# A change to a kernel

A Trainium2 kernel in raw Bass. Each change is traced through the code before it is run; then its result is given, and at the end why.

## The inputs

The reference program's inputs, by name, type and shape:

~~~text
x: float32 [4, 512, 128]
ctx_1024: float32 [4, 32, 128]
L0_attn_gate_w: float32 [128, 1, 7]
L0_attn_gate_b: float32 [128]
L0_attn_cand_w: float32 [128, 1, 7]
L0_attn_cand_b: float32 [128]
L0_attn_log_decay: float32 [128]
L0_attn_out_w: float32 [128, 128]
L0_attn_out_b: float32 [128]
L0_attn_norm_w: float32 [128]
L0_xattn_ln1_g: float32 [128]
L0_xattn_ln1_b: float32 [128]
L0_xattn_ln2_g: float32 [128]
L0_xattn_ln2_b: float32 [128]
L0_xattn_Wq: float32 [128, 1024]
L0_xattn_Wkv: float32 [128, 2048]
L0_xattn_Wo: float32 [1024, 128]
L0_ffn_Wq: float32 [128, 128]
L0_ffn_bq: float32 [128]
L0_ffn_Wk: float32 [128, 128]
L0_ffn_bk: float32 [128]
L0_ffn_Wv: float32 [128, 128]
L0_ffn_bv: float32 [128]
L0_ffn_Wo: float32 [128, 128]
L0_ffn_bo: float32 [128]
L0_ffn_router_w: float32 [128, 1]
L0_ffn_router_b: float32 [1]
L0_ffn_W1: float32 [4, 128, 512]
L0_ffn_b1: float32 [4, 512]
L0_ffn_W2: float32 [4, 512, 128]
L0_ffn_b2: float32 [4, 128]
L0_ffn_ln1_g: float32 [128]
L0_ffn_ln1_b: float32 [128]
L0_ffn_ln2_g: float32 [128]
L0_ffn_ln2_b: float32 [128]
L1_attn_norm1_w: float32 [128]
L1_attn_norm2_w: float32 [128]
L1_attn_conv_w: float32 [128, 4]
L1_attn_conv_b: float32 [128]
L1_attn_wq: float32 [128, 128]
L1_attn_wk: float32 [128, 128]
L1_attn_wv: float32 [128, 128]
L1_attn_wb: float32 [128, 16]
L1_attn_wa: float32 [128, 16]
L1_attn_wo: float32 [128, 128]
L1_attn_wg: float32 [128, 345]
L1_attn_wu: float32 [128, 345]
L1_attn_wd: float32 [345, 128]
L1_xattn_Wq: float32 [128, 128]
L1_xattn_bq: float32 [128]
L1_xattn_Wk: float32 [128, 128]
L1_xattn_bk: float32 [128]
L1_xattn_Wv: float32 [128, 128]
L1_xattn_bv: float32 [128]
L1_xattn_Wo: float32 [128, 128]
L1_xattn_bo: float32 [128]
L1_ffn_ln1_w: float32 [128]
L1_ffn_ln2_w: float32 [128]
L1_ffn_wqkv: float32 [192, 128]
L1_ffn_wo: float32 [128, 128]
L1_ffn_gate_w: float32 [8, 128]
L1_ffn_w13: float32 [8, 512, 128]
L1_ffn_w2: float32 [8, 128, 256]
~~~

## The kernel

This version passes the check below. Parts that the changes do not touch are left out, as marked.

~~~python
from contextlib import ExitStack
import numpy as np
import concourse.bass as bass
from concourse import mybir
ALU = mybir.AluOpType
ACT = mybir.ActivationFunctionType
AX = mybir.AxisListType
F32 = mybir.dt.float32
I32 = mybir.dt.int32
BF16 = mybir.dt.bfloat16
B, T, D = 4, 512, 128
H, HD = 16, 8
XH, XD = 16, 64
S = 32
# ... lines 15 to 22 left out
PV_AT = 7
# ... lines 24 to 32 left out
QK_AT = (1, 3)
VEC = {}
for _n, _w in (("gate_w", 7), ("cand_w", 7), ("gate_b", 1), ("cand_b", 1), ("log_decay", 1), ("out_b", 1),
               ("norm_w", 1), ("x_ln1_g", 1), ("x_ln1_b", 1), ("x_ln2_g", 1), ("x_ln2_b", 1), ("f_bq", 1),
# ... lines 37 to 54 stand in the diff
def program(nc, xT, ctxT, vecs, groups, out, stages=6):
    ctx = ExitStack()
    with ctx:
        def sb(name, cols, dt=F32):
            return ctx.enter_context(nc.sbuf_tensor(name, [128, cols], dt))
        sem_of = {}
        def sem(name):
            if name not in sem_of:
                sem_of[name] = ctx.enter_context(nc.semaphore(name))
            return sem_of[name]
        vec = sb("vec", NVEC)
        x_cur = sb("x_cur", B * T).rearrange("p (b t) -> p b t", b=B)
        x_aux = sb("x_aux", B * T).rearrange("p (b t) -> p b t", b=B)
        cent = sb("cent", B * T).rearrange("p (b t) -> p b t", b=B)
# ... lines 69 to 71 left out
        stat = sb("stat", 64)
# ... lines 73 to 78 left out
        wt = {}
        for g, cols in GROUPS.items():
            at = 0
            for n, w in cols:
# ... lines 83 to 89 stand in the diff
            c = VEC[name][0] + i
            return vec[:, c:c + n]
        class Carve:
            def __init__(self):
# ... lines 94 to 99 left out
        ident, ones = wt["ident"], wt["ones"]
        class Norm:
# ... lines 102 to 108 left out
            def tmp(self, buf, n):
                _, _, w, slot = self.chunks[n]
                return buf[:, slot, 0:w]
            def pe(self, e):
                def mean(n):
                    src, _, w, slot = self.chunks[n]
# ... lines 115 to 118 left out
                def var(n):
                    src, _, w, slot = self.chunks[n]
# ... lines 121 to 124 left out
                             stop=True).then_inc(sem("norm_var"), 1)
# ... lines 126 to 135 left out
                    e.wait_ge(sem("norm_var"), self.first + n + 1)
                    e.activation(self.tmp(dev, n), ps[:, 4 + slot, 0:w], ACT.Ln,
                                 bias=v(self.eps)).then_inc(sem("norm_ln"), 1)
                    e.wait_ge(sem("norm_ln"), self.first + n + 1)
# ... lines 140 to 143 left out
            def dve_squares(self, e):
                for n, (src, dst, w, slot) in enumerate(self.chunks):
                    c = src
                    if self.mean:
                        c = self.tmp(cent, n)
                        e.wait_ge(sem("norm_mean"), self.first_mean + n + 1)
                        e.tensor_tensor(c, src, ps[:, slot, 0:w], ALU.subtract).then_inc(sem("norm_cent"), 1)
# ... lines 151 to 156 left out
            def dve_scale(self, e):
                for n, (src, dst, w, slot) in enumerate(self.chunks):
                    c = self.tmp(cent, n) if self.mean else src
                    e.wait_ge(sem("norm_dev"), self.first + n + 1)
                    if self.gain is None:
                        e.tensor_tensor(dst, c, self.tmp(dev, n), ALU.mult).then_inc(sem("norm_done"), 1)
# ... lines 163 to 172 left out
            def done(self, n):
# ... lines 174 to 185 left out
        def counted(name, base=0, step=1):
            return [(sem(name), base + step * (b + 1)) for b in range(B)]
# ... lines 188 to 194 left out
        def link(e, ins):
            link_count[0] += 1
            ins.then_inc(sem("dve_link"), 1)
            e.wait_ge(sem("dve_link"), link_count[0])
# ... lines 199 to 211 left out
        def load_x(e):
# ... lines 213 to 215 left out
            e.dma_start(x_cur[:, :, :], xT).then_inc(sem("load_x"), 16)
# ... lines 217 to 261 left out
        def b1_pool(e):
            e.wait_ge(sem("load_vec"), 16)
            e.wait_ge(sem("load_wA"), 16)
            for k in range(TAPS):
                e.tensor_scalar(diag[:, k, :], ident, v("gate_w", k), 1.0, ALU.mult, ALU.mult).then_inc(sem("b1_diag"), 1)
        def b1_pe(e):
# ... lines 268 to 278 left out
            for b in range(B):
# ... lines 280 to 282 left out
                e.matmul(ps[:, b, :], wt["out_w"], hid[:, b, :], start=True, stop=True).then_inc(sem("b1_proj"), 1)
# ... lines 284 to 299 left out
        class Attn:
# ... lines 301 to 328 left out
            def keys(self, u):
                return (u % QB + 1) * 128 if self.causal else (KEYS if self.wide else T)
# ... lines 331 to 343 left out
                    e.wait_ge(sem("exp_done"), n - deep + 1)
# ... lines 345 to 356 left out
            def neg_max(self, e, b, u):
# ... lines 358 to 360 left out
                    e.wait_ge(sem("exp_done"), n - 3)
# ... lines 362 to 365 left out
                e.tensor_reduce(self.nm[:, u % 4:u % 4 + 1], self.s_view(u), AX.XY if self.wide else AX.X, ALU.max,
                                negate=True).then_inc(sem("max_done"), 1)
            def exp(self, e, b, u):
                n = self.base + b * UNITS + u
                e.wait_ge(sem("max_done"), n + 1)
# ... lines 371 to 376 left out
                             accum_out=self.sm[:, u % 4:u % 4 + 1]).then_inc(sem("exp_done"), 1)
            def normalise(self, e, b, u):
                n = self.base + b * UNITS + u
                e.wait_ge(sem("exp_done"), n + 1)
# ... lines 381 to 385 left out
            def transpose(self, e, b, u):
                n = self.base + b * UNITS + u
                e.wait_ge(sem("prob_done"), n + 1)
                if n >= 2:
                    e.wait_ge(sem("evacuated"), n - 1)
                for k in range((u % QB + 1) if self.causal else 4):
                    i = e.transpose(ps[:, 4 + u % 2, k * 128:k * 128 + 128], self.p[:, u % self.np, k * 128:k * 128 + 128],
                                    ident)
                i.then_inc(sem("transposed"), 1)
                if self.wide and u % QB == QB - 1:
                    if b * XH + u // QB >= 1:
                        e.wait_ge(sem("ctx_probs"), b * XH + u // QB)
                    for q in range(QB):
                        i = e.transpose(ps[0:S, 6, q * 128:q * 128 + 128],
                                        self.p[:, (u - QB + 1 + q) % self.np, T:KEYS], ident)
                    i.then_inc(sem("ctx_turned"), 1)
# ... lines 402 to 412 left out
            def pv(self, e, b, g, parts=range(4)):
# ... lines 414 to 416 left out
                if parts[0] == 0:
                    e.wait_ge(sem("evacuated"), self.base + b * UNITS + (h0 + per) * QB)
# ... lines 419 to 421 left out
                    elif self.pv0 + b * (H // per) + g >= 1:
                        e.wait_ge(sem("pv_read"), self.pr0 + b * (H // per) + g)
# ... lines 424 to 434 left out
        if stages >= 2:
# ... lines 436 to 454 left out
            at7 = {u: n_ + 1 for n_, u in enumerate(uses7)}
# ... lines 456 to 458 left out
            def b2_pe(e):
                def b7(use):
                    if at7[use] > 1:
                        e.wait_ge(sem("bank7_read"), at7[use] - 1)
                at.bank_wait = b7
                e.wait_ge(sem("load_wB"), 16)
                e.wait_ge(*n_ctx.done(0))
# ... lines 466 to 471 left out
                def proj(what, n_):
                    b, hp = n_ // 8, n_ % 8
                    if hp == 0:
                        e.wait_ge(*n_lat.done(b))
# ... lines 476 to 484 left out
                for b in range(B):
                    e.wait_ge(*n_lat.done(b))
                    for k in range(5):
                        src = x_aux[:, b, k * 128:k * 128 + 128] if k < 4 else ctx_ln[:, b * S:b * S + S]
                        m = 128 if k < 4 else S
                        for a in range(2):
# ... lines 491 to 493 left out
                            if b >= 1 and j % 10 < 2:
                                e.wait_ge(sem("evacuated"), at.base + b * UNITS)
# ... lines 496 to 514 left out
            def b2_act(e):
                e.wait_ge(sem("b2_zeros"), 1)
                for hp in range(8):
                    e.wait_ge(sem("ctx_k_proj"), hp + 1)
                    e.copy(at.kc[:, hp, :], ps[:, hp % 4, 0:B * S]).then_inc(sem("ctx_k_read"), 1)
                for b in range(B):
                    for k in range(5):
# ... lines 522 to 524 left out
                        for a in range(2):
                            j = b * 10 + 2 * k + a
                            e.wait_ge(sem("v_proj"), j + 1)
                            dst = at.vv[:, k, a * 512:a * 512 + 512] if k < 4 else at.vc[0:S, a * 512:a * 512 + 512]
                            e.copy(dst, ps[0:m, 4 + j % 2, :]).then_inc(sem("v_read"), 1)
# ... lines 530 to 534 left out
            def b2_dve(e):
                written, pvs = [0], [0]
                e.wait_ge(sem("b2_zeros"), 1)
                def qread(b, hp):
                    written[0] += 1
                    e.wait_ge(sem("bank7_written"), written[0])
# ... lines 541 to 546 left out
                def kread(b, hp):
                    written[0] += 1
                    e.wait_ge(sem("bank7_written"), written[0])
# ... lines 550 to 562 left out
                def total(b):
                    e.wait_ge(sem("b2_out"), b + 1)
                    e.tensor_tensor(x_aux[:, b, :], ps[:, 7, :], x_cur[:, b, :], ALU.add).then_inc(sem("bank7_read"), 1)
# ... lines 566 to 598 left out
            dve_steps.append(b2_dve)
            pool_steps.append(b2_pool)
            n = make_norm(batches(x_aux, x_cur), [(sem("bank7_read"), at7["out", b]) for b in range(B)])
            add_norm(n)
            final = n
# ... lines 604 to 613 stand in the diff
            q_pack, k_pack = packs
# ... lines 615 to 656 stand in the diff
                             stop=True).then_inc(written, 1)
                def pv(n_):
                    G, p = n_ // 4, n_ % 4
                    b = G // 4
                    e.wait_ge(exp_done, 4 * n_ + 4)
# ... lines 662 to 682 stand in the diff
                        i = e.matmul(ps[:, step % S1, 0:keys(u)], q_pack[pack][0:ROWS, h, q * 128:q * 128 + 128],
                                     k_pack[pack][0:ROWS, h, 0:keys(u)], start=True, stop=not causal,
                                     skip_group_check=True)
                        if causal:
# ... lines 687 to 694 stand in the diff
                            if G2 == 0:
                                e.wait_ge(ones_rows, 32 * (nth + 1))
                        if m >= S2:
                            e.wait_ge(exp_done, m - S2 + 1)
                        pack = (G2 // 4) % 2
                        q0 = k * 128 if causal else 0
                        i = e.matmul(ps[:, S1 + m % S2, q0:T], k_pack[pack][0:ROWS + 3, h, k * 128:k * 128 + 128],
                                     q_pack[pack][0:ROWS + 3, h, q0:T], start=True, stop=not causal,
                                     skip_group_check=True)
                        if causal:
# ... lines 705 to 731 stand in the diff
                        b = G // 4
                        e.wait_ge(b7_read, at7["v", b, 0] - 1)
                        for k in range(4):
# ... lines 735 to 779 stand in the diff
                        else:
                            e.wait_ge(s_, base + step)
                            if step == 1:
                                i = e.tensor_tensor(rest, x, part[:, 0, :], ALU.subtract)
                            elif step == 2:
                                i = e.tensor_copy(part[:, 1, :], rest)
                            else:
                                i = e.tensor_tensor(part[:, 2, :], rest, part[:, 1, :], ALU.subtract)
# ... lines 788 to 793 stand in the diff
                    link(e, e.tensor_copy(wt_bf[:, 128:256], wt["causal"]))
                def qk(b, j):
                    e.wait_ge(written, at7["qk", b, j])
                    if b and j == 0:
                        e.wait_ge(split_q, 4 * b)
                        e.wait_ge(split_k, 4 * b)
                    bank = ps[:, 7 if b else 4 + j, :]
                    if rope:
                        e.scalar_tensor_tensor(out=dev[:, j, :], in0=bank, scalar=SC if j < 2 else 1.0,
                                               in1=wt["sin" if j % 2 else "cos"], op0=ALU.mult,
                                               op1=ALU.mult).then_inc(b7_read, 1)
                        if j % 2:
                            e.wait_ge(b7_read, at7["qk", b, j])
                            e.tensor_tensor(dev[:, j - 1, :], dev[:, j - 1, :], dev[:, j, :],
                                            ALU.add).then_inc(qk_ready, 1)
                    else:
                        if j == 0:
                            i = e.tensor_scalar(dev[:, 0, :], bank, v("f_bq"), SC, ALU.add, ALU.mult)
                        else:
                            i = e.tensor_scalar(dev[:, 2, :], bank, v("f_bk"), None, ALU.add)
# ... lines 814 to 845 stand in the diff
                        b = G // 4
                        e.wait_ge(written, at7["v", b, 0])
                        e.wait_ge(vv_set, 3 * (nth + 1))
                        if b >= 2:
                            e.wait_ge(part_done, 16 * (b - 1))
                        out_v = vv[:, b % 2, :, :, 0:HD]
                        in_v = ps[:, 7, :].rearrange("p (k h d) -> p k h d", k=4, h=H)
                        if bias_v:
                            bias = wt[bias_v].rearrange("p (h d) -> p h d", h=H).unsqueeze(1).to_broadcast(
                                [128, 4, H, HD])
# ... lines 856 to 919 stand in the diff
            pool_steps.append(pool)
            sp_steps.append(sp)
            return [(b7_read, at7["out", b, 0]) for b in range(B)]
        if stages >= 3:
            b3_res = narrow(0, x_cur, [final.done(b) for b in range(B)], x_aux, "b3", "wC", "f_Wq", "f_Wk", "f_Wv", "f_Wo",
                            bias_v="f_bv")
# ... lines 926 to 934 left out
            def moe_pe(e):
                e.wait_ge(sem("load_wM0"), 16)
                def route(b):
                    e.wait_ge(*n3.done(b))
                    if b == 0:
                        e.wait_ge(*n3.done(3))
# ... lines 941 to 977 left out
            def moe_dve(e):
# ... lines 979 to 995 left out
                def total(b):
                    e.wait_ge(sem("moe_down"), (b + 1) * NI)
                    e.wait_ge(sem("masks"), b + 1)
                    link(e, e.tensor_tensor(x_aux[:, b, :], ps[:, 4 + b % 2, :], x_aux[:, b, :], ALU.add))
                    for ex in range(E0):
                        i = e.scalar_tensor_tensor(out=x_aux[:, b, :], in0=mask[:, b % 2, ex, :],
                                                   scalar=v("f_b2", ex), in1=x_aux[:, b, :], op0=ALU.mult, op1=ALU.add)
                        if ex < E0 - 1:
                            link(e, i)
                    i.then_inc(sem("b3_sum"), 1)
# ... lines 1006 to 1030 left out
        def gated(tag, per, rows, src, src_done, w_gate, w_up, w_down, act_r, weight=None, load=None, weight_ready=None,
                  extra=None):
            s_up, s_silu, s_prod, s_down = (sem(f"{tag}_{x}") for x in ("up", "silu", "prod", "down"))
# ... lines 1034 to 1071 left out
            def dve(e):
                for step in extra.get("dve_first", ()):
                    step(e)
                for b in range(B):
# ... lines 1076 to 1083 left out
                    extra["total"](e, b).then_inc(sem(tag + "_sum"), 1)
# ... lines 1085 to 1148 left out
                e.activation(alpha, ps[:, 0, :], ACT.Sigmoid, bias=v("four")).then_inc(sem("b4_act_read"), 1)
# ... lines 1150 to 1162 left out
                    e.activation(r, r, ACT.Ln, bias=v("eps6")).then_inc(sem("b4_ln"), 1)
# ... lines 1164 to 1382 left out
        if stages >= 5:
# ... lines 1384 to 1458 left out
            def b5_dve(e):
# ... lines 1460 to 1470 left out
                def heads(b):
# ... lines 1472 to 1476 left out
                def total(b):
                    e.wait_ge(sem("b5_out"), b + 1)
                    e.scalar_tensor_tensor(out=x_aux[:, b, :], in0=ps[:, 6 + b % 2, :], scalar=v("c_bo"),
                                           in1=x_cur[:, b, :], op0=ALU.add, op1=ALU.add).then_inc(sem("b5_sum"), 1)
                hs = lambda x: x.unsqueeze(2).to_broadcast([128, H, S])
                for n_ in range(N5 + 8):
                    if n_ < N5:
                        a = n_ % 4
                        score = ps[:, n_ % 2, :].rearrange("p (h s) -> p h s", h=H)
# ... lines 1486 to 1491 left out
                    if 1 <= n_ <= N5:
# ... lines 1493 to 1495 left out
                        e.reciprocal(st5[:, 2, a, :], st5[:, 1, a, :]).then_inc(sem("b5_recip"), 1)
# ... lines 1497 to 1514 left out
        if stages >= 6:
# ... lines 1516 to 1555 left out
            def r_wide(e, b, ex):
# ... lines 1557 to 1560 left out
                e.copy(wide_w[:, b % 2, ex, :], ps[:, 6 + ex % 2, :]).then_inc(sem("r_wide"), 1)
            def top2_a(e, b):
# ... lines 1563 to 1567 left out
                e.tensor_tensor(pr, lg, bc(r1[0]), ALU.subtract).then_inc(sem("r_shift"), 1)
# ... lines 1569 to 1659 left out
        def store(e):
            for b in range(B):
                e.wait_ge(*final.done(b))
                e.dma_start(out[:, b, :], x_cur[:, b, :]).then_inc(sem("stored"), 16)
# ... lines 1664 to 1667 left out
        def _(eng):
# ... lines 1669 to 1671 left out
        def _(eng):
# ... lines 1673 to 1675 left out
        def _(eng):
# ... lines 1677 to 1679 left out
        def _(eng):
            for step in dve_steps:
                step(eng)
        @block.gpsimd
        def _(eng):
            for step in pool_steps:
# ... lines 1686 to 1696 stand in the diff
def layouts(i):
    f = np.float32
    one = lambda a: np.asarray(a).reshape(-1, 1)
    vec = {
        "gate_w": i["L0_attn_gate_w"].reshape(D, 7), "cand_w": i["L0_attn_cand_w"].reshape(D, 7),
# ... lines 1702 to 1711 left out
        "norm1_w": one(i["L1_attn_norm1_w"]), "norm2_w": one(i["L1_attn_norm2_w"]),
        "conv_w": i["L1_attn_conv_w"], "conv_b": one(i["L1_attn_conv_b"]),
        "c_bq": one(i["L1_xattn_bq"]), "c_bk": one(i["L1_xattn_bk"]), "c_bv": one(i["L1_xattn_bv"]),
        "c_bo": one(i["L1_xattn_bo"]), "m_ln1_w": one(i["L1_ffn_ln1_w"]), "m_ln2_w": one(i["L1_ffn_ln2_w"]),
# ... lines 1716 to 1722 stand in the diff
        assert vec[n].shape == (128, w), (n, vec[n].shape)
    tr = np.transpose
    qkv = i["L1_ffn_wqkv"]
    group = np.repeat(np.arange(4), 4)
    mk = qkv[128:160].reshape(4, 8, 128)[group].reshape(128, 128)
    mv = qkv[160:192].reshape(4, 8, 128)[group].reshape(128, 128)
    swap = lambda w: w.reshape(16, 2, 4, 128)[:, ::-1].reshape(128, 128)
# ... lines 1730 to 1747 left out
    mats = {
        "out_w": tr(i["L0_attn_out_w"]), "ident": np.eye(128, dtype=f), "ones": np.full((128, 128), 1.0 / D, f),
        "Wq": i["L0_xattn_Wq"], "Wkv": i["L0_xattn_Wkv"],
# ... lines 1751 to 1757 stand in the diff
        "v_s": tr(i["L1_attn_wv"].reshape(128, 32, 4), (0, 2, 1)).reshape(128, 128),
        "b_s": np.repeat(i["L1_attn_wb"], 2, 1), "a_s": np.repeat(i["L1_attn_wa"], 2, 1),
        "o_s": o_s.reshape(128, 2048), "wg": i["L1_attn_wg"], "wu": i["L1_attn_wu"], "wd": wd.reshape(128, 384),
# ... lines 1761 to 1767 stand in the diff
    }
    arrays = {"xT": feature_major(i["x"]), "ctxT": feature_major(i["ctx_1024"]).reshape(128, B * S),
              "vecs": np.concatenate([vec[n] for n in VEC], 1)}
# ... lines 1771 to 1785 left out
~~~

## The check

Each version is built for the chip and then run in the instruction-level simulator with its race detector on. The run must end, and the outputs must be finite and agree with the reference within bounds. A version can fail by a data race, a semaphore race, a deadlock, NaN or inf, wrong values, a read of memory that it has not written, or a refusal by the build. The simulator fills memory that was never written with NaN and refuses most reads of bytes that still belong to an earlier tile. The race detector takes semaphore waits and drains, with what follows from them, as order. Queue order serves between TensorE's matmuls and transposes, except in the row-tile case below; on another engine it does not order a compute instruction's write after an earlier compute instruction's read, whatever the distance. It also counts as data races, when nothing orders them, two engines on one PSUM bank and 32-partition quadrant, reads included; two matmuls from different row tiles of one tiling mode into one bank and quadrant; and two Pool instructions in which different Q7 cores both read or both write the same 16 partitions, the cores being counted from each operand's start partition. A wait on an engine's compute instruction covers its earlier compute instructions. Most reads of SBUF or PSUM bytes last written under another tensor's name are refused, padding included.

## Change 1, to the kernel above

~~~diff
--- before.py
+++ after.py
@@ -37,18 +37,18 @@
                ("f_bk", 1), ("f_bo", 1), ("router_b", 1), ("f_b1", 16), ("f_b2", 4), ("f_ln1_g", 1),
                ("f_ln1_b", 1), ("f_ln2_g", 1), ("f_ln2_b", 1), ("norm1_w", 1), ("norm2_w", 1), ("conv_w", 4),
                ("conv_b", 1), ("c_bq", 1), ("c_bk", 1), ("c_bv", 1), ("c_bo", 1), ("m_ln1_w", 1), ("m_ln2_w", 1),
-               ("eps_attn", 1), ("eps5", 1), ("eps6", 1), ("four", 1), ("head_mask", 16), ("sum_pick", 4), ("tie_rank", 32)):
+               ("eps_attn", 1), ("eps5", 1), ("eps6", 1), ("four", 1), ("head_mask", 16), ("tie_rank", 32)):
     VEC[_n] = (sum(w for _, w in VEC.values()), _w)
 NVEC = sum(w for _, w in VEC.values())
 GROUPS = {
     "wA": (("out_w", 128), ("ident", 128), ("ones", 128)),
     "wB": (("Wq", 1024), ("Wkv", 2048), ("Wo", 1024)),
-    "wC": (("f_Wq", 128), ("f_Wk", 128), ("f_Wv", 128), ("f_bv", 128), ("f_Wo", 512), ("router", 128)),
+    "wC": (("f_Wq", 128), ("f_Wk", 128), ("f_Wv", 128), ("f_bv", 128), ("f_Wo", 128), ("router", 128)),
     "wM0": (("W1", 2048), ("W2", 2048)),
     "wD": (("q_s", 256), ("k_s", 256), ("v_s", 128), ("b_s", 32), ("a_s", 32), ("o_s", 2048), ("wg", FI),
            ("wu", FI), ("wd", 384)),
     "wE": (("c_Wq", 128), ("c_Wk", 128), ("c_Wv", 128), ("c_Wo", 128), ("v_mask", 512)),
-    "wF": (("m_q", 128), ("m_qr", 128), ("m_k", 128), ("m_kr", 128), ("m_v", 128), ("m_wo", 512), ("m_gate", 8),
+    "wF": (("m_q", 128), ("m_qr", 128), ("m_k", 128), ("m_kr", 128), ("m_v", 128), ("m_wo", 128), ("m_gate", 8),
            ("cos", 512), ("sin", 512), ("causal", 128), ("sel", 1024)),
     "wM1": (("w13", 4096), ("w2", 2048)),
 }
@@ -83,7 +83,7 @@
                 wt[n] = place[g][:, at:at + w]
                 at += w
         wt_bf = sb("wt_bf", 256, BF16)
-        arena_cols = 28160
+        arena_cols = 28928
         arena = sb("arena", arena_cols)
         ps = ctx.enter_context(nc.psum_tensor("ps", [128, 8, 512], F32))
         def v(name, i=0, n=1):
@@ -604,10 +604,12 @@
         def narrow(nth, src, src_ready, dst, tag, load, wq, wk, wv, wo, bias_v=None, rope=None):
             causal = rope is not None
             SC = HD ** -0.5
-            NG, LAG, STEPS = B * 4, 2, B * 4 + 3
+            NG, LAG = B * 4, 32
             S1, S2 = 3, 2
             ROWS = 9 * HD
             NQ = 4 if rope else 2
+            RAW_AT = LAG + PV_AT + 13
+            STEPS = 16 * NG + RAW_AT - 4
             c = Carve()
             packs = [[c(H * T // 2).bitcast(BF16).rearrange("p (h t) -> p h t", h=H) for _ in range(2)]
                      for _ in range(2)]
@@ -615,42 +617,51 @@
             p_t = c(8 * T).rearrange("p (s t) -> p s t", s=8)
             vv = c(2 * 4 * H * 32).rearrange("p (a k h n) -> p a k h n", a=2, k=4, h=H)
             parts = c(2 * 3 * T // 2).bitcast(BF16).rearrange("p (w i t) -> p w i t", w=2, i=3)
-            raw = c(2 * T).rearrange("p (a t) -> p a t", a=2)
-            m_t, m_rest = c(128)[0:16], c(128)[0:16]
-            m_parts = c(192)[0:16].bitcast(BF16).rearrange("p (i t) -> p i t", i=3)
-            rs_wide = c(T)
+            turned = c(2 * T).rearrange("p (a c r) -> p a c r", a=2, r=32)
+            comb = c(T).rearrange("p (c r) -> p c r", r=32)
+            m_rest = c(16).rearrange("p (h q) -> p h q", h=4)
+            m_pad = c(2 * 24).bitcast(BF16).rearrange("p (a q i h) -> p a q i h", a=2, q=4, i=3)
+            m_sb = c(T).bitcast(BF16).rearrange("p (a t) -> p a t", a=2)[0:12]
+            ident_bf = c(64).bitcast(BF16)
             ones_row = p_t[0:3, 7, 0:T // 2].bitcast(BF16)
-            nm = stat[:, 16:48].rearrange("p (a u) -> p a u", a=2)
-            rs = stat[:, 48:64]
-            ot = cent
+            nm = stat[:, 16:48].rearrange("p (a h q) -> p a h q", a=2, h=4)
+            rs = stat[:, 0:16]
+            ot = cent[:, 0, :]
             scr = nc.dram_tensor(tag + "_parts", (B, 2, 3 * HD, H * T), BF16, kind="Internal").ap()
-            scr_m = nc.dram_tensor(tag + "_maxima", (NG, 3, 16 * 128), BF16, kind="Internal").ap()
-            (score, max_done, score2, exp_done, turned, m_split, m_out, m_rows, part_done, raw_done, b6_read, written,
-             b7_read, qk_ready, split_q, split_k, parts_out, packed, rs_spread) = (
-                sem(f"{tag}_{x}") for x in ("score", "max", "score2", "exp", "turned", "m_split", "m_out", "m_rows",
-                                            "part", "raw", "b6_read", "written", "b7_read", "qk_ready", "split_q",
-                                            "split_k", "parts_out", "packed", "rs_spread"))
+            (score, max_done, score2, exp_done, m_split, m_rows, part_done, written, b7_read, split_q, split_k,
+             parts_out, packed) = (
+                sem(f"{tag}_{x}") for x in ("score", "max", "score2", "exp", "m_split", "m_rows", "part", "written",
+                                            "b7_read", "split_q", "split_k", "parts_out", "packed"))
+            m_turned, m_copied, raw_turned, rs_done, comb_done, ot_done, qk_ready = (
+                sem(f"narrow_{x}") for x in ("m_turned", "m_copied", "raw_turned", "rs_done", "comb", "ot", "qk_ready"))
+            groups_0, batches_0 = nth * NG, nth * B
+            first_pack = [sem(f"first_pack{hg}") for hg in range(4)]
             ones_set, vv_set, ones_rows = (sem(x) for x in ("ones_set", "vv_set", "ones_rows"))
             group_w = lambda G: slice(G % 4 * 4, G % 4 * 4 + 4)
+            def raw_group(step):
+                g, r = divmod(step - RAW_AT, 16)
+                return g, r
             uses = [("qk", 0, j) for j in range(NQ)]
-            for G in range(STEPS):
-                if G % 4 == 0 and G // 4 + 1 < B:
-                    uses += [("qk", G // 4 + 1, j) for j in range(NQ)]
-                if G % 4 == 0 and G // 4 < B:
+            for step in range(STEPS):
+                G, u = step // 16, step % 16
+                g, r = raw_group(step)
+                if G % 4 == 0 and G // 4 + 1 < B and u % 3 == 0 and 3 <= u < 3 + 3 * NQ:
+                    uses.append(("qk", G // 4 + 1, u // 3 - 1))
+                if G % 4 == 0 and G // 4 < B and u == 15:
                     uses.append(("v", G // 4, 0))
-                if G % 4 == 2 and G >= 6:
-                    uses.append(("out", (G - 6) // 4, 0))
+                if r == 5 and g >= 0 and g % 4 == 3:
+                    uses.append(("out", g // 4, 0))
+            if ("out", B - 1, 0) not in uses:
+                uses.append(("out", B - 1, 0))
             at7 = {u: n_ + 1 for n_, u in enumerate(uses)}
-            def at6(G, i):
-                before = min(max(G - 1, 0), NG) + 2 * min(max(G - 3, 0), NG)
-                return before + (1 if 1 <= G <= NG and i else 0) + (i if i else 1)
             def keys(u):
                 return (u % 4 + 1) * 128 if causal else T
             def pe(e):
                 e.wait_ge(sem("load_" + load), 16)
-                e.wait_ge(*src_ready[B - 1])
                 mats = [wt[w] for w in ([wq, rope[0], wk, rope[1]] if rope else [wq, wk])]
                 def qk(b, j):
+                    if j == 0:
+                        e.wait_ge(*src_ready[b])
                     if b:
                         e.wait_ge(b7_read, at7["qk", b, j] - 1)
                     e.matmul(ps[:, 7 if b else 4 + j, :], mats[j], src[:, b, :], start=True,
@@ -662,21 +673,27 @@
                     if p == 0:
                         e.wait_ge(b7_read, at7["v", b, 0])
                         if G:
-                            e.wait_ge(raw_done, G)
+                            e.wait_ge(raw_turned, groups_0 + G)
                     q0 = p * 128 if causal else 0
                     for j in range(4):
                         i = e.matmul(ps[32 * j:32 * j + 32, 5, q0:T], vv[:, b % 2, p, G % 4 * 4 + j, :],
                                      p_t[:, n_ % 2 * 4 + j, q0:T], start=(p == 0), stop=(p == 3),
                                      skip_group_check=True)
                     i.then_inc(part_done, 1)
+                def out(b):
+                    e.wait_ge(ot_done, batches_0 + b + 1)
+                    e.wait_ge(b7_read, at7["out", b, 0] - 1)
+                    e.matmul(ps[:, 7, :], wt[wo], ot, start=True, stop=True).then_inc(written, 1)
                 for j in range(NQ):
                     qk(0, j)
-                for step in range(STEPS * 16):
+                for step in range(STEPS):
                     G, u = step // 16, step % 16
                     if G < NG:
                         h, q = G % 4 * 4 + u // 4, u % 4
-                        if u == 0 and G % 4 == 0:
-                            e.wait_ge(packed, 16 * 12 * (G // 4 + 1))
+                        if u == 0 and G < 4:
+                            e.wait_ge(first_pack[G], 16 * 12 * (nth + 1))
+                        if u == 0 and G % 4 == 0 and G:
+                            e.wait_ge(packed, 16 * 12 * (G // 4))
                         if step >= S1:
                             e.wait_ge(max_done, step - S1 + 1)
                         pack = (G // 4) % 2
@@ -687,8 +704,9 @@
                             i = e.matmul(ps[:, step % S1, q * 128:q * 128 + 128], wt_bf[:, 0:128], wt_bf[:, 128:256],
                                          start=False, stop=True, skip_group_check=True)
                         i.then_inc(score, 1)
-                    if 2 <= G < NG + 2:
-                        G2, m = G - LAG, step - 16 * LAG
+                    m = step - LAG
+                    if 0 <= m < 16 * NG:
+                        G2 = m // 16
                         h, k = G2 % 4 * 4 + u % 4, u // 4
                         if u == 0:
                             e.wait_ge(m_rows, 16 * (G2 + 1))
@@ -705,27 +723,18 @@
                             i = e.matmul(ps[:, S1 + m % S2, q0:q0 + 128], wt_bf[:, 128:256], wt_bf[:, 0:128],
                                          start=False, stop=True, skip_group_check=True)
                         i.then_inc(score2, 1)
-                    n_ = (step - 16 * LAG - PV_AT) // 4
-                    if (step - PV_AT) % 4 == 0 and 0 <= n_ < 4 * NG:
+                    n_ = (step - LAG - PV_AT) // 4
+                    if (step - LAG - PV_AT) % 4 == 0 and 0 <= n_ < 4 * NG:
                         pv(n_)
-                    if u == 1 and 1 <= G <= NG:
-                        e.wait_ge(max_done, 16 * G)
-                        if at6(G, 0) > 1:
-                            e.wait_ge(b6_read, at6(G, 0) - 1)
-                        e.transpose(ps[0:16, 6, 0:128], nm[:, (G - 1) % 2, :], ident).then_inc(turned, 1)
-                    if u == 5 and G >= 3:
-                        e.wait_ge(raw_done, G - 2)
-                        e.wait_ge(b6_read, at6(G, 1) - 1)
-                        for q in range(4):
-                            i = e.matmul(ps[:, 6, 4 * q:4 * q + 4], raw[:, (G - 3) % 2, q * 128:q * 128 + 128],
-                                         v("sum_pick", 0, 4), start=True, stop=True)
-                        i.then_inc(turned, 1)
-                    if u == 8 and G >= 3:
-                        e.wait_ge(rs_spread, G - 2)
-                        for q in range(4):
-                            i = e.matmul(ps[:, 6, q * 128:q * 128 + 128], rs_wide[:, q * 128:q * 128 + 128], ident,
+                    if u == 5 and 1 <= G <= NG:
+                        e.wait_ge(m_split, 4 * G)
+                        if G >= 2:
+                            e.wait_ge(m_copied, groups_0 + G - 1)
+                        for qt in range(4):
+                            i = e.matmul(ps[0:12, 6, qt * 128:qt * 128 + 128],
+                                         m_pad[:, (G - 1) % 2, qt].rearrange("p i h -> p (i h)"), ident_bf,
                                          start=True, stop=True)
-                        i.then_inc(turned, 1)
+                        i.then_inc(m_turned, 1)
                     if G % 4 == 0 and G // 4 + 1 < B and u % 3 == 0 and 3 <= u < 3 + 3 * NQ:
                         qk(G // 4 + 1, u // 3 - 1)
                     if G % 4 == 0 and G // 4 < B and u == 15:
@@ -735,45 +744,42 @@
                             i = e.matmul(ps[:, 7, k * 128:k * 128 + 128], src[:, b, k * 128:k * 128 + 128], wt[wv],
                                          start=True, stop=True)
                         i.then_inc(written, 1)
-                    if G % 4 == 2 and G >= 6 and 11 <= u < 15:
-                        b, g = (G - 6) // 4, u - 11
-                        if g == 0:
-                            e.wait_ge(b6_read, at6(G, 2))
-                            e.wait_ge(b7_read, at7["out", b, 0] - 1)
-                        i = e.matmul(ps[:, 7, :], wt[wo][:, g * 128:g * 128 + 128], ot[:, g, :], start=(g == 0),
-                                     stop=(g == 3), skip_group_check=True)
-                        if g == 3:
-                            i.then_inc(written, 1)
+                    g, r = raw_group(step)
+                    if r == 5 and g >= 0 and g % 4 == 3 and g < NG - 1:
+                        out(g // 4)
+                out(B - 1)
             def act(e):
                 e.wait_ge(parts_out, 32)
-                for i in (1, 2):
-                    pack_k(e, 0, i)
-                for m in range(16 * (NG + 1)):
-                    G, u = m // 16 + LAG, m % 16
-                    if m < 16 * NG:
+                for hg in range(4):
+                    for i in range(3):
+                        pack_k(e, 0, i, slice(4 * hg, 4 * hg + 4), first_pack[hg])
+                for step in range(STEPS):
+                    G, u = step // 16, step % 16
+                    if u == 7 and 1 <= G <= NG:
+                        e.wait_ge(m_turned, groups_0 + G)
+                        if G >= 3:
+                            e.wait_ge(m_rows, 16 * (G - 2))
+                        e.copy(m_sb[:, (G - 1) % 2, :], ps[0:12, 6, :]).then_inc(m_copied, 1)
+                    if u == 8 and 1 <= G <= NG:
+                        e.wait_ge(m_copied, groups_0 + G)
+                        if G >= 2:
+                            e.wait_ge(m_rows, 16 * (G - 1))
+                        e.dma_start(q_pack[(G - 1) // 4 % 2][ROWS:ROWS + 3, group_w(G - 1), :],
+                                    m_sb[:, (G - 1) % 2, :]).then_inc(m_rows, 16)
+                    m = step - LAG
+                    if 0 <= m < 16 * NG:
                         e.wait_ge(score2, m + 1)
                         if m >= 8:
                             e.wait_ge(part_done, (m - 8) // 4 + 1)
                         q0 = u // 4 * 128 if causal else 0
                         e.activation(p_t[:, m % 8, q0:T], ps[:, S1 + m % S2, q0:T], ACT.Exp).then_inc(exp_done, 1)
-                    if u == 3 and G >= 3:
-                        e.wait_ge(part_done, 4 * (G - 2))
-                        if G >= 5:
-                            e.wait_ge(b6_read, at6(G - 2, 2))
-                        e.copy(raw[:, (G - 3) % 2, :], ps[:, 5, :]).then_inc(raw_done, 1)
-                    if u == 6 and G >= 3:
-                        e.wait_ge(b6_read, at6(G, 1))
-                        if G >= 4:
-                            e.wait_ge(turned, at6(G - 1, 2))
-                        e.copy(rs_wide.rearrange("p (n r) -> p n r", r=32),
-                               rs.unsqueeze(2).to_broadcast([128, 16, 32])).then_inc(rs_spread, 1)
             def split(e, b, which):
                 for step in range(4):
                     for w in which:
                         s_, base = (split_q, split_k)[w], 4 * b
                         x, rest, part = dev[:, 2 * w, :], dev[:, 2 * w + 1, :], parts[:, w, :, :]
                         if step == 0:
-                            e.wait_ge(qk_ready, 2 * b + w + 1)
+                            e.wait_ge(qk_ready, 2 * batches_0 + 2 * b + w + 1)
                             if b:
                                 e.wait_ge(parts_out, 16 * 2 * b)
                             i = e.tensor_copy(part[:, 0, :], x)
@@ -788,6 +794,7 @@
                         i.then_inc(s_, 1)
             def dve(e):
                 e.memset(ones_row, 1.0).then_inc(ones_set, 1)
+                link(e, e.tensor_copy(ident_bf, ident))
                 if causal:
                     e.wait_ge(sem("load_" + load), 16)
                     e.tensor_copy(wt_bf[:, 0:128], ident)
@@ -814,32 +821,47 @@
                         i.then_inc(b7_read, 1)
                         e.wait_ge(b7_read, at7["qk", b, j])
                         e.nop().then_inc(qk_ready, 1)
+                def total(b):
+                    e.wait_ge(written, at7["out", b, 0])
+                    if bias_v:
+                        o = e.scalar_tensor_tensor(out=dst[:, b, :], in0=ps[:, 7, :], scalar=v("f_bo"),
+                                                   in1=x_cur[:, b, :], op0=ALU.add, op1=ALU.add)
+                    else:
+                        o = e.tensor_tensor(dst[:, b, :], ps[:, 7, :], x_cur[:, b, :], ALU.add)
+                    o.then_inc(b7_read, 1)
+                def turn_back(b):
+                    e.wait_ge(comb_done, groups_0 + 4 * (b + 1))
+                    if b:
+                        e.wait_ge(written, at7["out", b - 1, 0])
+                    e.transpose(ot, comb.rearrange("p c r -> p (c r)")).then_inc(ot_done, 1)
                 for j in range(NQ):
                     qk(0, j)
                 split(e, 0, (0, 1))
-                for step in range(STEPS * 16):
+                for step in range(STEPS):
                     G, u = step // 16, step % 16
                     if G < NG:
                         e.wait_ge(score, step + 1)
                         if u == 0 and G >= 2:
-                            e.wait_ge(turned, at6(G - 1, 0))
-                        e.tensor_reduce(nm[:, G % 2, u:u + 1], ps[:, step % S1, 0:keys(u)], AX.X, ALU.max,
-                                        negate=True).then_inc(max_done, 1)
-                    if u == 2 and 1 <= G <= NG:
-                        e.wait_ge(turned, at6(G, 0))
-                        if G >= 2:
                             e.wait_ge(m_split, 4 * (G - 1))
-                        e.tensor_copy(m_t, ps[0:16, 6, 0:128]).then_inc(b6_read, 1)
-                    if u == 6 and G >= 3:
-                        e.wait_ge(turned, at6(G, 1))
-                        e.reciprocal(rs, ps[:, 6, 0:16]).then_inc(b6_read, 1)
-                    if u == 9 and G >= 3:
-                        G3 = G - 3
-                        e.wait_ge(turned, at6(G, 2))
-                        if G3 % 4 == 0 and G3:
-                            e.wait_ge(written, at7["out", G3 // 4 - 1, 0])
-                        e.tensor_tensor(ot[:, G3 % 4, :], raw[:, G3 % 2, :], ps[:, 6, :],
-                                        ALU.mult).then_inc(b6_read, 1)
+                        e.tensor_reduce(nm[:, G % 2, u // 4, u % 4:u % 4 + 1], ps[:, step % S1, 0:keys(u)], AX.X,
+                                        ALU.max, negate=True).then_inc(max_done, 1)
+                    g, r = raw_group(step)
+                    if 0 <= g < NG:
+                        if r == 0:
+                            e.wait_ge(part_done, 4 * g + 4)
+                            if g >= 2:
+                                e.wait_ge(comb_done, groups_0 + g - 1)
+                            e.transpose(turned[:, g % 2].rearrange("p c r -> p (c r)"),
+                                        ps[:, 5, :]).then_inc(raw_turned, 1)
+                        if r == 1:
+                            e.wait_ge(raw_turned, groups_0 + g + 1)
+                            if g:
+                                e.wait_ge(comb_done, groups_0 + g)
+                            e.reciprocal(rs, turned[:, g % 2, :, HD]).then_inc(rs_done, 1)
+                        if r == 4 and g % 4 == 3 and g < NG - 1:
+                            turn_back(g // 4)
+                        if r == 7 and g % 4 == 3 and g < NG - 1:
+                            total(g // 4)
                     if G % 4 == 0 and G // 4 + 1 < B and u % 3 == 1 and 3 <= u < 3 + 3 * NQ:
                         qk(G // 4 + 1, u // 3 - 1)
                     if G % 4 == 1 and G // 4 < B and u == 0:
@@ -856,64 +878,70 @@
                             e.tensor_tensor(out_v, in_v, bias, ALU.add).then_inc(b7_read, 1)
                         else:
                             e.tensor_copy(out_v, in_v).then_inc(b7_read, 1)
-                    if G % 4 == 2 and G >= 6 and u == 15:
-                        b = (G - 6) // 4
-                        e.wait_ge(written, at7["out", b, 0])
-                        if bias_v:
-                            o = e.scalar_tensor_tensor(out=dst[:, b, :], in0=ps[:, 7, :], scalar=v("f_bo"),
-                                                       in1=x_cur[:, b, :], op0=ALU.add, op1=ALU.add)
-                        else:
-                            o = e.tensor_tensor(dst[:, b, :], ps[:, 7, :], x_cur[:, b, :], ALU.add)
-                        o.then_inc(b7_read, 1)
+                turn_back(B - 1)
+                total(B - 1)
             def pool(e):
                 e.wait_ge(*src_ready[B - 1])
                 e.memset(vv[:, 0, :, :, :], 0.0).then_inc(vv_set, 1)
                 e.memset(vv[:, 1, :, :, :], 0.0).then_inc(vv_set, 1)
                 e.wait_ge(vv_set, 3 * nth + 2)
                 e.memset(vv[:, :, :, :, HD:HD + 1].rearrange("p a k h n -> p (a k h) n"), 1.0).then_inc(vv_set, 1)
-                for G in range(NG + 1):
-                    if G:
-                        s_, base = m_split, 4 * (G - 1)
-                        e.wait_ge(b6_read, at6(G, 0))
-                        if G >= 2:
-                            e.wait_ge(m_out, 16 * (G - 1))
-                        e.tensor_copy(m_parts[:, 0, :], m_t).then_inc(s_, 1)
-                        e.wait_ge(s_, base + 1)
-                        e.tensor_tensor(m_rest, m_t, m_parts[:, 0, :], ALU.subtract).then_inc(s_, 1)
-                        e.wait_ge(s_, base + 2)
-                        e.tensor_copy(m_parts[:, 1, :], m_rest).then_inc(s_, 1)
-                        e.wait_ge(s_, base + 3)
-                        e.tensor_tensor(m_parts[:, 2, :], m_rest, m_parts[:, 1, :], ALU.subtract).then_inc(s_, 1)
-                        e.wait_ge(s_, base + 4)
-                        e.dma_start(scr_m[G - 1].rearrange("i (u t) -> u i t", u=16), m_parts).then_inc(m_out, 16)
-                        e.wait_ge(m_out, 16 * G)
-                        e.dma_start(q_pack[(G - 1) // 4 % 2][ROWS:ROWS + 3, group_w(G - 1), :],
-                                    scr_m[G - 1].rearrange("i (h t) -> i h t", h=4)).then_inc(m_rows, 16)
+                def split_max(G):
+                    base = 4 * G
+                    m_t, pad = nm[:, G % 2], m_pad[:, G % 2].rearrange("p q i h -> p i h q")
+                    e.wait_ge(max_done, 16 * (G + 1))
+                    if G >= 2:
+                        e.wait_ge(m_turned, groups_0 + G - 1)
+                    e.tensor_copy(pad[:, 0], m_t).then_inc(m_split, 1)
+                    e.wait_ge(m_split, base + 1)
+                    e.tensor_tensor(m_rest, m_t, pad[:, 0], ALU.subtract).then_inc(m_split, 1)
+                    e.wait_ge(m_split, base + 2)
+                    e.tensor_copy(pad[:, 1], m_rest).then_inc(m_split, 1)
+                    e.wait_ge(m_split, base + 3)
+                    e.tensor_tensor(pad[:, 2], m_rest, pad[:, 1], ALU.subtract).then_inc(m_split, 1)
+                def combine(g):
+                    e.wait_ge(rs_done, groups_0 + g + 1)
+                    if g % 4 == 0 and g:
+                        e.wait_ge(ot_done, batches_0 + g // 4)
+                    e.tensor_tensor(comb[:, :, 8 * (g % 4):8 * (g % 4) + 8], turned[:, g % 2, :, 0:HD],
+                                    rs.unsqueeze(2).to_broadcast([128, 16, HD]), ALU.mult).then_inc(comb_done, 1)
+                for G in range(NG + 4):
+                    if 1 <= G <= NG:
+                        split_max(G - 1)
+                    if G >= 4:
+                        combine(G - 4)
                     if G % 4 < 2 and G // 4 + 1 < B:
                         split(e, G // 4 + 1, (G % 4,))
-            def pack_k(e, b, i):
+            def pack_k(e, b, i, heads, done):
                 for j in range(3):
                     r = 24 * i + 8 * j
-                    e.dma_start(k_pack[b % 2][r:r + 8, :, :], scr[b, 1, 8 * i:8 * i + 8].rearrange(
-                        "r (h t) -> r h t", h=H)).then_inc(packed, 16)
+                    e.dma_start(k_pack[b % 2][r:r + 8, heads, :], scr[b, 1, 8 * i:8 * i + 8].rearrange(
+                        "r (h t) -> r h t", h=H)[:, heads, :]).then_inc(done, 16)
+            def pack_q(e, b, i, heads, done):
+                e.dma_start(q_pack[b % 2][24 * i:24 * i + 24, heads, :],
+                            scr[b, 0].rearrange("r (h t) -> r h t", h=H)[:, heads, :]).then_inc(done, 16)
             def sp(e):
-                e.wait_ge(ones_set, nth + 1)
-                for a in range(2):
-                    e.dma_start(k_pack[a][ROWS:ROWS + 3, :, :],
-                                ones_row.unsqueeze(1).to_broadcast([3, H, T])).then_inc(ones_rows, 16)
                 for b in range(B):
                     for w in range(2):
                         e.wait_ge((split_q, split_k)[w], 4 * b + 4)
                         e.dma_start(scr[b, w].rearrange("(i d) (h t) -> (d h) i t", i=3, h=H),
                                     parts[:, w, :, :]).then_inc(parts_out, 16)
                     e.wait_ge(parts_out, 16 * 2 * (b + 1))
+                    if b == 0:
+                        for hg in range(4):
+                            for i in range(3):
+                                pack_q(e, 0, i, slice(4 * hg, 4 * hg + 4), first_pack[hg])
+                        e.wait_ge(ones_set, nth + 1)
+                        for a in range(2):
+                            e.dma_start(k_pack[a][ROWS:ROWS + 3, :, :],
+                                        ones_row.unsqueeze(1).to_broadcast([3, H, T])).then_inc(ones_rows, 16)
+                        continue
                     if b >= 2:
                         e.wait_ge(score2, 64 * (b - 1))
                     for i in range(3):
-                        e.dma_start(q_pack[b % 2][24 * i:24 * i + 24, :, :],
-                                    scr[b, 0].rearrange("r (h t) -> r h t", h=H)).then_inc(packed, 16)
-                    for i in (range(3) if b else (0,)):
-                        pack_k(e, b, i)
+                        pack_q(e, b, i, slice(0, H), packed)
+                    for i in range(3):
+                        pack_k(e, b, i, slice(0, H), packed)
             pe_steps.append(pe)
             act_steps.append(act)
             dve_steps.append(dve)
@@ -1686,11 +1714,9 @@
                 step(eng)
 def feature_major(a):
     return np.ascontiguousarray(np.transpose(a, (2, 0, 1)))
-def spread_rows(w):
+def group_rows(w):
     n = w.shape[1]
-    out = np.zeros((4, 32, 4, n), w.dtype)
-    out[:, :8] = np.transpose(w.reshape(4, 4, 8, n), (1, 2, 0, 3))
-    return out.reshape(128, 4 * n)
+    return np.ascontiguousarray(np.transpose(w.reshape(4, 4, 8, n), (1, 0, 2, 3))).reshape(128, n)
 def by_dim(w, axis):
     parts = w.shape[:axis] + (H, HD) + w.shape[axis + 1:]
     return np.ascontiguousarray(np.swapaxes(w.reshape(parts), axis, axis + 1)).reshape(w.shape)
@@ -1716,7 +1742,6 @@
         "eps_attn": np.full((128, 1), 1.1920929e-07, f), "eps5": np.full((128, 1), 1e-5, f),
         "eps6": np.full((128, 1), 1e-6, f), "four": np.full((128, 1), 4.0, f),
         "head_mask": np.repeat(np.eye(H, dtype=f), HD, 0),
-        "sum_pick": (np.arange(128)[:, None] == 32 * np.arange(4)[None, :] + HD).astype(f),
         "tie_rank": np.tile(np.arange(E1, 0, -1).astype(f), (128, 4)),
     }
     for n, (_, w) in VEC.items():
@@ -1751,7 +1776,7 @@
         "Wo": tr(i["L0_xattn_Wo"].reshape(8, 128, 128), (1, 0, 2)).reshape(128, 1024),
         "f_Wq": by_dim(i["L0_ffn_Wq"], 1), "f_Wk": by_dim(i["L0_ffn_Wk"], 1), "f_Wv": i["L0_ffn_Wv"],
         "f_bv": np.repeat(i["L0_ffn_bv"].reshape(1, 128), 128, 0),
-        "f_Wo": spread_rows(i["L0_ffn_Wo"]), "router": np.repeat(i["L0_ffn_router_w"], 128, 1),
+        "f_Wo": group_rows(i["L0_ffn_Wo"]), "router": np.repeat(i["L0_ffn_router_w"], 128, 1),
         "W1": tr(i["L0_ffn_W1"], (1, 0, 2)).reshape(128, 2048),
         "W2": tr(i["L0_ffn_W2"].reshape(16, 128, 128), (1, 0, 2)).reshape(128, 2048),
         "q_s": dhv(ws[0]), "k_s": dhv(ws[1]),
@@ -1761,7 +1786,7 @@
         "c_Wq": tr(i["L1_xattn_Wq"]), "c_Wk": tr(i["L1_xattn_Wk"]), "c_Wv": tr(i["L1_xattn_Wv"]),
         "c_Wo": tr(i["L1_xattn_Wo"]), "v_mask": vm,
         "m_q": by_dim(tr(qkv[:128]), 1), "m_qr": by_dim(tr(swap(qkv[:128])), 1), "m_k": by_dim(tr(mk), 1),
-        "m_kr": by_dim(tr(swap(mk)), 1), "m_v": tr(mv), "m_wo": spread_rows(tr(i["L1_ffn_wo"])), "m_gate": tr(i["L1_ffn_gate_w"]),
+        "m_kr": by_dim(tr(swap(mk)), 1), "m_v": tr(mv), "m_wo": group_rows(tr(i["L1_ffn_wo"])), "m_gate": tr(i["L1_ffn_gate_w"]),
         "cos": by_dim(cosT, 0), "sin": by_dim(sinT, 0), "causal": causal, "sel": sel.reshape(128, 1024),
         "w13": tr(i["L1_ffn_w13"], (2, 0, 1)).reshape(128, 4096),
         "w2": tr(i["L1_ffn_w2"].reshape(8, 128, 2, 128), (3, 0, 2, 1)).reshape(128, 2048),
~~~

### Trace

**Step 1. The hunks.**
- VEC and GROUPS: `sum_pick` goes, and `f_Wo` and `m_wo` shrink from 512 to 128 columns.
- Arena: 28160 to 28928 columns.
- `narrow` set-up: `LAG` becomes 32 steps, and there are new `RAW_AT`, `turned`, `comb`, `m_pad`, `m_sb`, `ident_bf`, `rs` in `stat[:, 0:16]`, semaphores `narrow_*` and `first_pack0..3`, and a new bank 7 use list.
- `pe`: the opening wait `src_ready[B - 1]` is replaced by `src_ready[b]` inside `qk` at `j == 0`. Bank 6 takes the turned maxima, and `out` is one matmul.
- `act`: packs k by head groups, copies bank 6 to `m_sb`, and issues the row DMA.
- - `dve`: transposes bank 5, takes reciprocals into `rs`, turns `comb` back, and adds totals.
- - `pool`: splits maxima into `m_pad` and combines.
- `sp`: `pack_q` by head groups, with the ones rows later.
- Host: `group_rows` replaces `spread_rows`.

**Step 2. Carving.** In columns: packs 4·4096 = 16384, `p_t` 4096, `vv` 4096, `parts` 1536, `turned` 1024, `comb` 512, `m_rest` 16, `m_pad` 48, `m_sb` 512, `ident_bf` 64. The sum is 28288, within 28928. The arena grows by 3 KiB while two weight groups shrink. The whole SBUF total cannot be formed from the printed lines.

**Step 3. Do the transposes and the new weight order agree?** `ps[32j+n, 5, 32c+t]` goes to `turned[32j+t, c, n]` in 32×32 blocks, so the row sum is at n = HD. `combine(g)` fills `comb[32j+t, c, 8(g%4)+d]`, and the second transpose puts that at `ot[32j+8(g%4)+d, 32c+t]`. Head is 4(g%4)+j. `group_rows` transposes (g, j, d) to (j, g, d), the same row order. Values agree.

**Step 4. Maxima path.** `m_pad` holds 2·4·3·4 = 96 bf16 in 48 columns. The matmul has stationary [128,12] and moving `ident_bf` [128,128], both bf16, and gives `ps[0:12, 6, ...]` with row 4i+h. `m_sb` is [12, 512], and its DMA target is [3, 4, 512]. Element counts agree at 6144 and so does the order, but the shapes differ; no printed line shows whether the builder takes that, so it stays a small doubt.

Is `m_sb` reused early? At G=3 the copy goes to slot 0 after `m_rows` 16, the first DMA. At G=16 it waits for 224, fourteen DMAs, and the slot's last reader was the fourteenth. Each DMA also waits for the one before, so the counts cannot be met by mixed increments.

Is `m_pad` reused early? `split_max(2)` waits for `m_turned` 1, the matmul that read slot 0. For `m_rest`, `m_split` at base+1 covers the previous group's last Pool read, since a wait on an instruction covers its earlier ones.

**Step 5. Bank 5 and the combine.** Group 0's last `pv` is at step 39 + 12 = 51, and DVE transposes at step 52 after `part_done` 4. `pv(4)` at PE step 55 waits for `raw_turned` 1. At g=2 the transpose waits for `comb_done` 1, which frees `turned` slot 0. At g=1 the reciprocal waits for `comb_done` 1, which frees `rs`. At g=15 the raw step is 292, and `STEPS` is 256 + 52 − 4 = 304, so r = 1 is reached, and the final `turn_back(3)` and `total(3)` follow the loop. The order closes in the middle and at the end.

**Step 6. Could the queues deadlock?** PE at step 16G+5 waits for `m_split` 4G, which needs maxima through step 16G−1, already scored. ACT at 16G+7 needs PE's step 16G+5. PE at step 16(G+1) needs the row DMA of group G−1, which ACT issues at 16G+8. `exp` number m is at ACT step m+32 and needs `pv` (m−8)//4, at PE step m+31 or sooner. No cycle shows.

**Step 7. Packing counts.** Each `first_pack[hg]` receives nine k DMAs from ACT and three q DMAs from SP, 192, and PE waits for 192·(nth+1). `packed` gets 192 per batch for b = 1, 2, 3. SP starts b=2 after `score2` 64, which follows PE's wait for `packed` 192. `narrow_qk_ready` has two per batch and base `2 * batches_0`. The ones rows are read from `p_t` slot 7 before `exp` 7, because `score2` 0 waits for `ones_rows`.

**Step 8. What did the removed `src_ready[B - 1]` wait cover?** Old code: `e.wait_ge(*src_ready[B - 1])` before any `qk`. New code: `if j == 0: e.wait_ge(*src_ready[b])`. The first trips are `qk(0, 0)` into bank 4 and `qk(0, 1)` into bank 5, from `ps[:, 7 if b else 4 + j, :]`. With b = 0 the `b7_read` wait is skipped. So both matmuls are held by `final.done(0)`, norm chunk 0, and `load_wC` alone.

The source of narrow 0 is the norm from `make_norm(batches(x_aux, x_cur), ...)`, four chunks. Its ACT side reads `ps[:, 4 + slot, 0:w]` in `e.activation(..., ACT.Ln, ...)` after `norm_var` `self.first + n + 1`. It then waits for its own `norm_ln` before the rest of that chunk. `norm_dev` for chunk 0 can thus come before Ln of chunk 1, and `dve_scale` for chunk 0 raises `norm_done` from that alone.

**Step 9. Does anything else order Ln of chunk 1 before `qk(0, 1)`?** PE's queue order covers PE's own variance matmuls, not ACT's read. `load_wC` comes from a weight DMA. `norm_done` for chunk 0 follows from ACT's chunk 0 work, while chunk 1's Ln is issued later on ACT. If chunk 1 has slot 1, ACT reads bank 5 while PE may write bank 5, all four quadrants. The slot assignment is left out; with two slots, chunk 3 would be in the same position, and bank 4 would be exposed by chunk 2 as well. One slot for every chunk, other than slot 1, would keep bank 5 clear, and the passing code's four-slot `cent` and `dev` views speak against that.

The router's PE code waits for `n3.done(b)` and, for b = 0, also for `n3.done(3)`, which is the shape needed here. Pool's retained `src_ready[B - 1]` guards only `vv`, and PE does not touch `vv` until later. The Trainium skill's PSUM page calls a TensorE write against a ScalarE read of one bank and quadrant a collision that the chip does not arbitrate.

Narrow 1, with `NQ = 4`, writes banks 4 to 7 under the same single wait, if its source is a norm of the same form; that call is left out.

**Step 10. Weighing.** The missing order at `qk(0, 1)` exists on every schedule, since the detector goes by waits, and it is met at the start of narrow 0, before any new maxima or transpose work. The mixed DMA shape could be refused by the build, but nothing printed says so. The forecast is a data race on PSUM bank 5 between PE's first projections and ACT's Ln of a later norm chunk.

Verdict before the run: it fails with a data race (chance of passing: 17 in 100).

### Result

The version failed with a data race.

~~~text
PsumBankConflict: PSUM bank conflict (core 0): PE WRITE(ps) and the earlier Activation READ(ps) both use PSUM bank 5, partitions 0-31, and nothing orders them: the earlier instruction is Activation instruction #598 and engine PE is only synchronized with Activation instructions through #597.
Prior Instruction I-10530 : ACT Activation wait:S[norm_var]>=15 out=[dt.float32@dev_set+512:[[2048, 128], [1, 512]]] in=[dt.float32@ps_set+2560:[[4096, 128], [1, 512]], dt.float32@vec_set+65:[[116, 128], [1, 1]], 1, 0] func=ActivationFunctionType.Ln  update:S[norm_ln]++1
Current Instruction I-4164 :  PE Matmult out=[dt.float32@ps_set+2560:[[4096, 128], [1, 512]]] in=[dt.float32@x_cur_set:[[2048, 128], [1, 512]], dt.float32@wC_sb_set+128:[[768, 128], [1, 128]]] start_tensor_calc=True stop_tensor_calc=True tile_size=(128, 128) tile_position=(0, 0)  update:S[b3_written]++1
~~~

## Trying a fix

Steps 8 and 9 found this fault: I-4164, incrementing `b3_written`, is `qk(0, 1)` writing bank 5 (2560/512); I-10530 is the later-chunk Ln, `norm_var` 15. The first projections need `src_ready[B - 1]`; the shared `qk` repairs both narrow calls.

~~~diff
--- before.py
+++ after.py
@@ -662,5 +662,5 @@
                 def qk(b, j):
                     if j == 0:
-                        e.wait_ge(*src_ready[b])
+                        e.wait_ge(*src_ready[b if b else B - 1])
                     if b:
                         e.wait_ge(b7_read, at7["qk", b, j] - 1)
~~~

The last chunk's completion covers every earlier Ln before banks 4 to 7 are written, as the passing version did. This wait asks for no new increment and takes no space, and its producers precede the narrow stage. The remaining risk is a second fault in the new maxima, combine or packing paths that the first race hid, including the differing DMA shapes and the left-out users of `stat`. Chance of passing: 77 in 100.

The patched version deadlocked.

~~~text
DeadlockException: Deadlock detected!
simulate(): machine quiescent with 14 timeline(s) still parked — deadlock:
  Core 0: PL waits for DVE, DVE waits for PL.
  Core 0: PL is stuck at I-19709 (EventSemaphore, just before kernel.py:895): b3_max (Sem106) is 105 and must be >= 112. DVE I-16054 (TensorReduce, kernel.py:846) would add 1, but comes 1 instruction after I-16052, where DVE is stuck; 150 more instructions would add to it.
  Core 0: DVE is stuck at I-16052 (StreamTranspose, kernel.py:836): narrow_comb (Sem122) is 3 and must be >= 4. PL I-19718 (TensorTen
~~~

### A second try, on top of the first

The run reports no bank 5 race, but a deadlock that the first fault hid. `RAW_AT` is 32 + 7 + 13 = 52, so `turn_back(0)` stands at DVE step 52 + 48 + 4 = 104. The maxima of steps 0 to 104 make `b3_max` 105. The transpose waits for `narrow_comb` 4, which is `combine(3)`. Pool has it at G = 7, behind `split_max(6)`, which waits for `b3_max` 112, or DVE step 111. Each waits for the other; the message is cut inside its DVE entry. The change's loop order is the fault. With `turn_back` at 16g + 56, as it stands for g = 3, 7 and 11, `combine(g)` must precede `split_max(g + 3)`: it needs DVE step 16g + 53, while that split needs 16g + 63. Swapping the two calls serves both narrow calls and leaves the bank 7 use list alone.

~~~diff
--- before.py
+++ after.py
@@ -907,8 +907,8 @@
                                     rs.unsqueeze(2).to_broadcast([128, 16, HD]), ALU.mult).then_inc(comb_done, 1)
                 for G in range(NG + 4):
+                    if G >= 4:
+                        combine(G - 4)
                     if 1 <= G <= NG:
                         split_max(G - 1)
-                    if G >= 4:
-                        combine(G - 4)
                     if G % 4 < 2 and G // 4 + 1 < B:
                         split(e, G // 4 + 1, (G % 4,))
~~~

`combine(g)` now follows only `split_max(g + 2)`, whose last maximum is step 16g + 47, so DVE can reach both the reciprocal and `turn_back`. PE's `m_split` wait at 16G + 5 needs `combine(G - 4)`, whose reciprocal is at 16G - 11, so no cycle returns there. Counts and space stay. The last combine still runs at G = 19. Later stages and narrow 1 have not yet been seen, and a race there remains possible. Chance of passing: 77 in 100.

The patched version passed the check.

The run confirms both patches together; the patched version was not run on a chip. The swap cures the deadlock; the wait cures the race but orders more than needed. "The first projections need `src_ready[B - 1]`" is too strong: beyond chunk 0, its source, `qk(0, j)` needs only that the Ln reads of bank 4 + j are done, likely that of chunk j; the lines that assign the slots are left out. "`combine(g)` now follows only `split_max(g + 2)`" is also too strong: where g % 4 is 1 or 2, a `split` of a later batch can stand between them, but none stands there for `combine(3)`. The patch gives up the change's early start of `qk(0, 0)` beside the later norm chunks.

## Why change 1 failed

The race is decided by the check's rule, with which the Trainium skill's PSUM page agrees: two engines on one bank and quadrant must be ordered, a read included. Before the change, `e.wait_ge(*src_ready[B - 1])` at the head of `pe` put the whole norm before PE's first projection. In the failing version `qk(0, 1)` adds no wait of its own, since `j` is 1 and `b` is 0.

The deadlock has its own rule: an engine runs its queue in order, so a wait that stands in front of a producer must not need a step of the consumer beyond the point where the consumer waits for that producer. Before the change Pool had no combine, and DVE had no `comb_done` to wait for.

A chip would be exposed to the race too: the page says that the hardware does not arbitrate, and overlapping accesses raise `PSUM_COLLISION` and can return wrong data. Whether these two would overlap in time there was not run.

The trace in hindsight. Step 8 decided the race, by asking what the removed `src_ready[B - 1]` had covered; step 9 ruled out other orders. Step 6's "No cycle shows" is false, and so is step 5's "The order closes in the middle": the first race ended the run before the cycle was met, and the first try's run then met it. Step 5 checked which count frees bank 5, `turned` slot 0 and `rs`, but not what stands before `combine(3)` in Pool's queue. In the patched version `combine(3)` follows `split_max(5)`, which needs `max_done` 96, and DVE has raised 105 when it waits.

Step 9's "If chunk 1 has slot 1" rested on a left-out slot assignment; the message shows an Ln with dev+512 and bank 5, so slot 1 was in use. The doubt in step 4 about the [12, 512] to [3, 4, 512] DMA is settled: the patched version keeps those lines and passed. Step 9's suspicion about narrow 1, with banks 4 to 7, was not reached by the first run; in the patched version the same line of `qk` waits for `src_ready[B - 1]` there too.

To carry over. When a wait for the last chunk of a producer is narrowed to the first, list every PSUM bank that the consumer then touches, and check that another engine's accesses to the same bank and quadrant, reads and writes, for the later chunks too, are still ordered against it. When work moves to another engine's queue, check also what stands in front of it there, and that none of it needs a step that the waiting engine reaches only after its wait for that work.
